# A change to a kernel

A Trainium2 kernel in raw Bass. Each change is traced through the code before it is run; then its result is given, and at the end why.

## The inputs

From the reference program:

~~~python
kernel_name = 'mk_seq_preln_d1_jaxref_r8_c4ad2c'
~~~

The reference program's inputs, by name, type and shape:

~~~text
L0_attn_x: float32 [8, 512, 128]
L0_attn_Wq: float32 [128, 16, 64]
L0_attn_bq: float32 [16, 64]
L0_attn_Wk: float32 [128, 16, 64]
L0_attn_bk: float32 [16, 64]
L0_attn_Wv: float32 [128, 16, 64]
L0_attn_bv: float32 [16, 64]
L0_attn_Wo: float32 [16, 64, 128]
L0_attn_bo: float32 [128]
L0_attn_gamma: float32 [128]
L0_attn_beta: float32 [128]
L0_ffn_router_w: float32 [64, 128]
L0_ffn_e_bias: float32 [64]
L0_ffn_Wg: float32 [64, 128, 64]
L0_ffn_Wu: float32 [64, 128, 64]
L0_ffn_Wd: float32 [64, 64, 128]
L0_ffn_SWg: float32 [128, 128]
L0_ffn_SWu: float32 [128, 128]
L0_ffn_SWd: float32 [128, 128]
~~~

## The kernel

This version passes the check below. Parts that the changes do not touch are left out, as marked.

~~~python
from contextlib import ExitStack
import concourse.bass as bass
from concourse import mybir
P = 128
F32 = mybir.dt.float32
F16 = mybir.dt.float16
BF16 = mybir.dt.bfloat16
ALU = mybir.AluOpType
ACT = mybir.ActivationFunctionType
AX = mybir.AxisListType
B, S, D = 8, 512, 128
H, K = 16, 64
HP = H // 2
PAIRS = B * HP
QT = S // P
TOK = B * S
NT = TOK // P
E, G, TOPG, TOPK = 64, 8, 4, 8
# ... lines 19 to 58 left out
def layer(nc, x, Wq, bq, Wk, bk, Wv, bv, Wo, bo, gamma, beta, router_w, e_bias,
          Wg, Wu, Wd, SWg, SWu, SWd, out):
    with ExitStack() as ctx:
        def sem(name):
            return ctx.enter_context(nc.semaphore(name))
        ARENA = 53200
        arena = ctx.enter_context(nc.sbuf_tensor("arena", [P, ARENA], F32))
        top = [0]
        def take(words, at=None):
            if at is None:
                at = top[0]
                top[0] += words
                assert top[0] <= ARENA, top[0]
            return arena[:, at:at + words]
        def f16(ap):
            return ap.bitcast(F16)
        xn = take(NT * D).rearrange("p (t d) -> p t d", t=NT)
        xT_hi_at, xT_lo_at = top[0], top[0] + TOK // 2
# ... lines 77 to 87 left out
        wq_hi, wq_lo, wk_hi, wk_lo, wv_hi, wv_lo = (
# ... lines 89 to 99 left out
        numlo_at = top[0]
# ... lines 101 to 111 left out
        raw_q, raw_k = (take(H * K, num_at + i * H * K) for i in range(2))
# ... lines 113 to 117 left out
        stat = take(8 * NT).rearrange("p (k t) -> p k t", k=8)
# ... lines 119 to 145 left out
        xin.append(tiles4(take(S)))
        for ring in (fT_hi, fT_lo):
            ring.append(f16(take(S // 2)))
        top[0] = stack_at + 2 * 2 * 4 * S // 2
        coef_rows.append(take(S)[0:E, :])
        prod = take(2 * S).rearrange("p (r q) -> p r q", r=2)
        hid = take(6 * S, num_at).rearrange("p (r q) -> p r q", r=6)
        hid_hi, hid_lo = (f16(take(6 * S // 2)).rearrange("p (r q) -> p r q", r=6) for _ in range(2))
        ysb = take(S)
        assert top[0] <= stack_at + 4 * 2 * 4 * S // 2 + 2 * 4 * S // 2
        coef_hbm = [nc.dram_tensor(f"coef_rows{i}", (E, S), F32, kind="Internal").ap() for i in range(2)]
        bank = [ctx.enter_context(nc.psum_tensor(f"bank{i}", [P, 1024], F32)) for i in range(4)]
        ps8 = [bank[i // 2][:, (i % 2) * 512:(i % 2) * 512 + 512] for i in range(8)]
        ps_st = [ps8[0], ps8[1], ps8[2]]
        ps_ctx = ps8[3]
        ps_proj = ps8[6]
        ps_turn = ps8[7]
        ps_gate = [ps8[4], ps8[0], ps8[1]]
# ... lines 164 to 170 stand in the diff
        w_in = [sem("w_in0"), sem("w_in1")]
        w_hi_done = sem("w_hi_done")
        w_split = sem("w_split")
        dve_step = sem("dve_step")
        act_step = sem("act_step")
        bv_spread = sem("bv_spread")
        a_norm = sem("a_norm")
        a_shift = sem("a_shift")
# ... lines 179 to 184 left out
        a_rstd = sem("a_rstd")
        qk_proj = sem("qk_proj")
        qk_hi = sem("qk_hi")
        qk_lo = sem("qk_lo")
# ... lines 189 to 193 left out
        max_done = sem("max_done")
# ... lines 195 to 199 left out
        exp_done = sem("exp_done")
# ... lines 201 to 245 left out
        def bank_c(m):
            return ps_turn
# ... lines 248 to 251 left out
        def work(m):
            return work_0 if m == 0 else work_n
        def x2(m):
            return xn[:, m * QT:(m + 1) * QT, :]
        def sfc(m):
            return tiles4(halves(xf)[0] if m == 0 else sfc_n)
# ... lines 258 to 268 stand in the diff
            for p, s in pieces:
                run(p, p % HP, p // HP, (s,))
        def wait(eng, s, value):
            if isinstance(value, int) and value <= 0:
                return
            eng.wait_ge(s, value)
        def upto(value, most):
            return min(value, most) if isinstance(value, int) else value
        def valid(pair, off=0):
            return not isinstance(pair, int) or 0 <= pair + off < PAIRS
        def steps(run, eng):
            for p in range(-3, FIRST):
                run(p, p % UNROLL, p // HP)
            with eng.Fori(0, (LOOP_END - FIRST) // UNROLL) as i:
                for u in range(UNROLL):
                    run(i * UNROLL + (FIRST + u), (FIRST + u) % UNROLL, i + (FIRST + u) // HP)
            for p in range(LOOP_END, PAIRS):
                run(p, p % UNROLL, p // HP)
        def batch_of(u, batch, off):
            return (u + off) % HP, batch + (u + off) // HP
        def blocks(eng, run):
            for n in range(B):
                run(n, n % 2, n == B - 1)
        block = ctx.enter_context(nc.Block())
        @block.sync
        def _(sp):
            xv = x.rearrange("b (t p) d -> p (b t) d", p=P)
            def vector(dst, src, done):
                with nc.allow_non_contiguous_dma(reason="small vectors"):
                    sp.dma_start(dst, src.rearrange("h k -> (h k)").rearrange("(n p) -> p n", p=P)).then_inc(done, 16)
            sp.dma_start(xn[:, 0:QT, :], xv[:, 0:QT, :]).then_inc(in_x0, 16)
            sp.dma_start(raw_q, Wq.rearrange("d h k -> d (h k)")).then_inc(in_qk, 16)
# ... lines 301 to 307 stand in the diff
                             Wo.rearrange("h k d -> (h k) d").rearrange("(n p) d -> p n d", p=P)).then_inc(in_vo, 16)
            def load_rest():
                vector(bv_c, bv, in_rest)
                for dst, src in ((gamma_b, gamma), (beta_b, beta), (bo_b, bo), (ebias_b, e_bias)):
                    sp.dma_start(dst, src.partition_broadcast(P)).then_inc(in_rest, 16)
# ... lines 313 to 318 stand in the diff
                return slice(n, n + 1) if isinstance(n, int) else bass.ds(n, 1)
            def load_x(m, r):
                sp.dma_start(xin[r], xb[rows(m)].rearrange("o p t d -> p (o t) d")).then_inc(x_in[r], 16)
            def turn(p, u):
                if valid(p, -2):
                    sp.wait_ge(ctx_lo, p - 2 + 1)
                    wait(sp, y_ps, p - 4 + 1)
                    for dst, src in ((ctxT_hi, ctx_h), (ctxT_lo, ctx_l)):
                        sp.dma_start_transpose(dst[:, u % 2, :].rearrange("p (t q) -> p t q", t=QT),
                                               src).then_inc(turned[u % 2], 16)
            def spread(r, k):
                for h in range(2):
                    sp.dma_start(coef_b[h * EXPERT:(h + 1) * EXPERT, (k - 1) % 4, :],
                                 coef_hbm[r][2 * k - 2 + h:2 * k - 1 + h, :].broadcast_to([EXPERT, S])
                                 ).then_inc(coef_in[(k - 1) % 4], 16)
            def run(p, u, batch):
                t = p + 3
                if p == ROUTE_0 - 1:
                    sp.wait_ge(scores_t, 8 * (p - 1))
                    load_x(0, 0)
                if valid(t):
                    wait(sp, scores_t, 8 * p)
                    r, z, odd = (u + 3) % 4, (u + 3) % 2, (u + 3) % 2
                    sp.wait_ge(qk_lo, 2 * t + 2)
                    for h in range(2):
                        a = flat[h * K:(h + 1) * K, z, :, :]
                        high, low = stack[0:K, r, h, :, :], stack[K:P, r, h, :, :]
                        if h == 0:
                            sp.dma_start(high[:, Q1:Q2 + 1, :], a[:, ZQH:ZQH + 1, :].broadcast_to([K, 2, S])).then_inc(stacked[odd], 16)
                            sp.dma_start(high[:, K1:K2 + 1, :], a[:, ZKH:ZKL + 1, :]).then_inc(stacked[odd], 16)
                            sp.dma_start(low[:, Q1:K1 + 1:2, :], a[:, ZQL:ZKH + 1:2, :]).then_inc(stacked[odd], 16)
# ... lines 350 to 359 stand in the diff
                    sp.wait_ge(scores_t, 8 * (PAIRS - 2))
                    sp.wait_ge(coef_out, 16)
                    for k in (1, 2):
                        spread(0, k)
                turn(p, u)
                w = p + 2
                if u % 2 == 0 and (not isinstance(w, int) or 0 <= w < PAIRS):
                    v, vb = batch_of(u, batch, 2)
                    tile, r = vb * (HP // 2) + v // 2 + 1, (v // 2 + 1) % 2
                    wait(sp, w_split, tile - 1)
                    j = tile - 1
                    e2 = slice(2 * j, 2 * j + 2) if isinstance(j, int) else bass.ds(j * 2, 2)
                    for n, src in enumerate((Wg, Wu)):
                        sp.dma_start(w_raw[:, r, n, :].rearrange("p (e i) -> p e i", e=2),
                                     src[e2].rearrange("e h i -> h e i")).then_inc(w_in[r], 16)
                    sp.dma_start(w_raw[:, r, 2, :], Wd[e2].rearrange("e i h -> (e i) h")).then_inc(w_in[r], 16)
            for p in range(-3, PAIRS):
                run(p, p % HP, p // HP)
            def send(n, r):
                sp.wait_ge(out_ready, n + 1)
                sp.dma_start(ov[rows(n)].rearrange("o p t d -> p (o t) d"), x2(n)).then_inc(out_sent, 16)
            def run_block(n, r, last):
                if n > 0:
                    sp.wait_ge(coef_sb, n + 1)
                    sp.dma_start(coef_hbm[r], coef_rows[r]).then_inc(coef_out, 16)
                    sp.wait_ge(coef_out, n * 16 + 16)
                for k in range(1 if n > 0 else 3, TILES):
                    if k > 4:
                        sp.wait_ge(prod_done, n * TILES + (k - 3))
                    elif n > 0:
                        sp.wait_ge(prod_done, n * TILES + (k - 4))
# ... lines 391 to 400 left out
            blocks(sp, run_block)
            send(B - 1, (B - 1) % 2)
            sp.wait_ge(out_sent, 16 * B)
        @block.gpsimd
        def _(pool):
# ... lines 406 to 410 left out
            pool.memset(v_hi[:, :, :, :, K:K + 1], 1.0).then_inc(pool_const, 1)
            pool.memset(half_pow, -0.5).then_inc(pool_const, 1)
            pool.memset(half_pow_a, -0.5).then_inc(pool_const, 1)
            pool.wait_ge(pool_const, 6)
            pool.memset(negmax, 0.0).then_inc(negmax_zero, 1)
            def deviations(tiles, counted):
# ... lines 417 to 423 stand in the diff
            def constants():
                pool.memset(post_eps, POST_EPS).then_inc(pool_const, 1)
                pool.memset(ln_eps, LN_EPS).then_inc(pool_const, 1)
                pool.memset(minus_one, -1.0).then_inc(pool_const, 1)
                pool.wait_ge(pool_const, 9)
            def route(m, r, k):
                if k in (3, 8):
                    done = m * 2 + (1 if k == 3 else 2)
                    pool.wait_ge(c_var, QT * done)
                    pool.tensor_tensor(veps, mean_var[:, :, 1], post_eps if k == 3 else ln_eps, ALU.add).then_inc(rstd_pow, 1)
                    pool.tensor_tensor(nmean, mean_var[:, :, 0], minus_one, ALU.mult).then_inc(rstd_pow, 1)
                    pool.wait_ge(rstd_pow, 3 * done - 1)
                    pool.tensor_tensor(rstd, veps, half_pow, ALU.pow).then_inc(rstd_pow, 1)
                    pool.wait_ge(rstd_pow, 3 * done)
                    pool.tensor_tensor(shift, nmean, rstd, ALU.mult).then_inc(rstd_done, 1)
                if k == 5:
                    pool.wait_ge(scaled, m + 1)
                    pool.tensor_tensor(ya, ya, gamma_b.unsqueeze(1).broadcast_to([P, QT, D]), ALU.mult).then_inc(gained, 1)
# ... lines 442 to 453 left out
            def run(p, u, batch):
                def lo(s):
                    for h in range(2):
                        pool.wait_ge(exp_done, 8 * p + 2 * s + h + 1)
                        if s == 0 and h == 0:
                            wait(pool, ctx_ps, 2 * (p - 2) + 2)
# ... lines 460 to 462 left out
                def split_weights():
                    v, vb = batch_of(u - u % 2, batch, 2)
                    tile, half = vb * (HP // 2) + v // 2, vb * (HP // 4) + v // 4
                    dst = slice(tile, tile + 1) if isinstance(tile, int) else bass.ds(tile, 1)
                    raw = w_raw[:, v // 2 % 2:v // 2 % 2 + 1, :, :]
                    if u % 2 == 0:
                        pool.wait_ge(w_in[v // 2 % 2], (half + 1) * 48)
                        pool.wait_ge(pool_const, 6)
                        pool.tensor_copy(w_hi[:, dst, :, :], raw).then_inc(w_hi_done, 1)
                    else:
                        pool.wait_ge(w_hi_done, tile + 1)
                        pool.wait_ge(pool_const, 6)
                        pool.tensor_tensor(w_lo[:, dst, :, :], raw, w_hi[:, dst, :, :],
                                           ALU.subtract).then_inc(w_split, 1)
                for s in range(4):
                    if valid(p) and not (isinstance(p, int) and p == PAIRS - 1):
# ... lines 479 to 484 stand in the diff
                    split_weights()
            steps(run, pool)
            def tile(t, r):
                pool.wait_ge(hid_hi_done, t + 1)
                wait(pool, down_done, t - 5)
                for q in range(2):
                    at = slice(q * S // 2, (q + 1) * S // 2)
                    last = pool.tensor_tensor(hid_lo[:, r, at], hid[:, r, at], hid_hi[:, r, at], ALU.subtract)
                last.then_inc(hid_lo_done, 1)
            def run_block(n, r, last):
                for k in range(1, TILES if last else TILES + 1):
                    if not last:
                        for part in (POOL_N if n else POOL_1).get(k, ()):
# ... lines 498 to 502 left out
        def _(act):
            n_act = [0]
            def step(ins):
                ins.then_inc(act_step, 1)
                n_act[0] += 1
            act.wait_ge(pool_const, 3)
            step(nc.scalar.activation(ident16, ident, ACT.Copy))
            for r in range(4):
                for h in range(2):
# ... lines 512 to 536 stand in the diff
                                                    bias=stat[:, 7, at:at + 1], scale=stat[:, 1, at:at + 1])
                    if t == QT - 1:
                        last.then_inc(a_norm, 1)
# ... lines 540 to 545 stand in the diff
                    for t in ((0, 1) if k == 4 else (2, 3)):
                        last = nc.scalar.activation(ya[:, t, :], ya[:, t, :], ACT.Identity,
                                                    bias=shift[:, t:t + 1], scale=rstd[:, t:t + 1])
                    if k == 5:
                        last.then_inc(scaled, 1)
                if k in (9, 10):
                    act.wait_ge(rstd_done, m * 2 + 2)
                    for t in ((0, 1) if k == 9 else (2, 3)):
                        last = nc.scalar.activation(xf[:, t, :], x2(m)[:, t, :], ACT.Identity,
                                                    bias=shift[:, t:t + 1], scale=rstd[:, t:t + 1])
                    if k == 10:
                        last.then_inc(xf_done, 1)
                if k == 11:
                    act.wait_ge(tr_c, m + 1)
                    nc.scalar.activation(fT_hi[r], bank_c(m), ACT.Copy).then_inc(tr_c_hi, 1)
                if k == 14:
                    act.wait_ge(logits, m + 1)
                    rows = bank_c(m)[:, 0:QT * E].rearrange("p (t e) -> p t e", t=QT)
                    if m == 0:
                        nc.scalar.activation(scores(m), rows, ACT.Exp, scale=-1.0).then_inc(logit_exp, 1)
                    else:
                        nc.scalar.activation(scores(m), rows, ACT.Sigmoid).then_inc(sigm, 1)
                if k == 30:
                    act.wait_ge(coef_t, m + 1)
                    wait(act, coef_out, (m - 1) * 16)
                    nc.scalar.activation(coef_rows[r], bank_c(m)[0:E, :], ACT.Copy).then_inc(coef_sb, 1)
            def run(p, u, batch, slots=range(4)):
                t = p + 3
                def hi(which, n):
                    act.wait_ge(qk_proj, 2 * t + which + 1)
# ... lines 576 to 580 left out
                def exponential(j):
                    if not valid(p):
                        return
                    if j == 0:
                        wait(act, ctx_ps, 2 * (p - 2) + 2)
                    act.wait_ge(scores_t, 8 * p + j + 1)
                    nc.scalar.activation(num[:, u % 2, j // 2, j % 2, :], ps_st[ST_BANK[j]], ACT.Exp).then_inc(exp_done, 1)
                for s in slots:
                    if s == 0:
                        if isinstance(p, int) and p == 1:
                            act.wait_ge(dve_step, A_DONE)
# ... lines 592 to 595 left out
                    if s == 1:
                        exponential(2)
                        if valid(p, 1):
                            act.wait_ge(max_done, 4 * (p + 1) + 4)
                            wait(act, maxrow_ps, p)
                            if isinstance(p, int) and p < 1:
                                act.wait_ge(negmax_zero, 1)
                            nc.scalar.activation(negmax[:, :, K:K + 2], rmax[:, (u + 1) % 2, :, :], ACT.Copy,
                                                 bias=EXP_SHIFT / ROW_SCALE, scale=-1.0 / ROW_SCALE).then_inc(negmax_done, 1)
# ... lines 605 to 607 left out
                    if s == 2:
                        if valid(p, 1):
                            act.wait_ge(maxrow_ps, p + 1 + 1)
                            nc.scalar.activation(stack[K:K + 2, (u + 1) % 4, :, Q2, :],
                                                 ps_turn[K:K + 2, :].unsqueeze(1).broadcast_to([2, 2, S]),
                                                 ACT.Copy).then_inc(maxrow, 1)
                        exponential(4)
                        if valid(p, -2):
                            act.wait_ge(ctx_done, 2 * (p - 2) + 2)
                            wait(act, turned[(u + 1) % 2], 32 * ((p - 3) // 2 + 1) if isinstance(p, int)
                                 else batch * (HP // 2 * 32) + 32 * ((u - 3) // 2 + 1))
                            nc.scalar.activation(ctx_h, ctxn[:, u % 2, :, :].rearrange("p t c -> p (t c)"),
                                                 ACT.Copy).then_inc(ctx_hi, 1)
                        exponential(5)
                    if s == 3:
                        exponential(6)
                        if valid(p):
                            act.wait_ge(v_proj, p + 1)
                            wait(act, ctx_ps, 2 * (p - 2) + 2)
                            nc.scalar.activation(v_hi[:, u % 2, :, :, 0:K],
                                                 ps_proj.rearrange("p (t h c) -> p t h c", t=QT, h=2),
                                                 ACT.Copy).then_inc(v_hi_done, 1)
# ... lines 630 to 638 left out
            def hid_hi_tile(t, r):
                act.wait_ge(hid_done, t + 1)
                wait(act, down_done, t - 5)
                nc.scalar.activation(hid_hi[:, r, :], hid[:, r, :], ACT.Copy).then_inc(hid_hi_done, 1)
            def take_sum(n):
                act.wait_ge(down_done, (n + 1) * TILES)
                nc.scalar.activation(ysb, ps_down, ACT.Copy).then_inc(y_copied, 1)
            def run_block(n, r, last):
                for k in range(1, TILES if last else TILES + 1):
# ... lines 648 to 651 left out
                    if isinstance(n, int) and n == 0:
                        tail(run, ACT_TAIL.get(k, ()))
                    if not last:
                        for part in (ACT_N if n else ACT_1).get(k, ()):
# ... lines 656 to 661 left out
            take_sum(B - 1)
        @block.vector
        def _(dve):
            n_step = [0]
            def step(ins):
                ins.then_inc(dve_step, 1)
                n_step[0] += 1
                dve.wait_ge(dve_step, n_step[0])
# ... lines 670 to 676 stand in the diff
            def variance(t0, t1, expected):
                dve.wait_ge(dve_step, n_step[0])
                m0, m1, c0, c1 = (stats_a[:, t0:t1, i] for i in (1, 4, 2, 5))
                st = stat[:, :, t0:t1]
                step_no_wait(nc.vector.tensor_tensor(st[:, 2, :], m0, m1, ALU.add))
                step_no_wait(nc.vector.tensor_tensor(st[:, 3, :], m0, m1, ALU.subtract))
                step(nc.vector.tensor_tensor(st[:, 4, :], c0, c1, ALU.add))
                step_no_wait(nc.vector.tensor_scalar(st[:, 0, :], st[:, 2, :], 0.5, None, ALU.mult))
                step(nc.vector.scalar_tensor_tensor(out=st[:, 5, :], in0=st[:, 3, :], scalar=0.25,
                                                    in1=st[:, 3, :], op0=ALU.mult, op1=ALU.mult))
                step(nc.vector.scalar_tensor_tensor(out=st[:, 2, :], in0=st[:, 4, :], scalar=1.0 / D,
                                                    in1=st[:, 5, :], op0=ALU.mult, op1=ALU.add))
                step(nc.vector.tensor_scalar(st[:, 6, :], st[:, 2, :], LN_EPS, None, ALU.add))
                assert n_step[0] == expected, (n_step[0], expected)
            dve.wait_ge(in_x0, 16)
            statistics(0, QT)
            variance(0, QT, A_VAR0)
            dve.wait_ge(a_rstd, 1)
            for t in range(QT):
                step_no_wait(nc.vector.tensor_scalar(xn[:, t, :], xn[:, t, :], stat[:, 0, t:t + 1],
                                                     stat[:, 1, t:t + 1], ALU.subtract, ALU.mult))
# ... lines 698 to 731 stand in the diff
                if (p, s) == (0, 3):
# ... lines 733 to 742 stand in the diff
            def route(m, r, k, part=None):
                def own(ins):
                    ins.then_inc(route_step, 1)
                    n_route[0] += 1
                def settled():
                    dve.wait_ge(route_step, n_route[0])
# ... lines 749 to 753 left out
                tiles = slice(some[0], some[-1] + 1)
# ... lines 755 to 758 left out
                if k == 1:
                    if isinstance(m, int) and m == 0:
                        dve.wait_ge(scores_t, 8 * ROUTE_0)
                        dve.wait_ge(y_added, HP)
# ... lines 763 to 773 left out
                if k == 12:
                    dve.wait_ge(tr_c_hi, m + 1)
                    at = slice(some[0] * P, (some[-1] + 1) * P)
# ... lines 777 to 788 left out
                n4, n2, n1 = QT * G * 4, QT * G * 2, QT * G
# ... lines 790 to 852 left out
                if k == 28:
                    nc.vector.tensor_tensor(sfc(m), sfc(m), share.unsqueeze(2).broadcast_to([P, QT, E]), ALU.mult).then_inc(coef, 1)
            def run(p, u, batch, slots=range(4)):
                t = p + 3
                def row_max(pair, up, q):
                    if not valid(pair):
                        return
                    if q == 0:
                        wait(dve, negmax_done, pair - 1)
                    dve.wait_ge(max_scores, 4 * pair + q + 1)
                    nc.vector.tensor_reduce(rmax[:, up % 2, q, :], max_bank(pair, q).rearrange("p (h k) -> p h k", h=2),
                                            AX.X, ALU.max).then_inc(max_done, 1)
                def low(which):
                    if not valid(t):
                        return
                    n = batch_of(u, batch, 3)[0]
                    dve.wait_ge(qk_hi, 2 * t + which + 1)
                    nc.vector.scalar_tensor_tensor(out=flat[:, (u + 3) % 2, (ZQL, ZKL)[which], :], in0=proj_bank(t, which),
                                                   scalar=(bq8, bk_c)[which][:, n:n + 1],
                                                   in1=flat[:, (u + 3) % 2, (ZQH, ZKH)[which], :],
                                                   op0=ALU.add, op1=ALU.subtract).then_inc(qk_lo, 1)
                def normalise(h):
# ... lines 875 to 878 left out
                    if h == 0:
                        wait(dve, ctx_lo, p - 2)
                    dve.wait_ge(ctx_ps, 2 * (p - 1) + h + 1)
                    nc.vector.reciprocal(rden[:, h, :], c[:, :, K]).then_inc(rden_done, 1)
                    dve.wait_ge(rden_done, 2 * (p - 1) + h + 1)
                    nc.vector.tensor_tensor(ctxn[:, o, :, h * K:(h + 1) * K], c[:, :, 0:K],
                                            rden[:, h, :].unsqueeze(2).broadcast_to([P, QT, K]),
                                            ALU.mult).then_inc(ctx_done, 1)
                for s in slots:
                    if s == 0:
                        row_max(p + 1, u + 1, 2)
                        if isinstance(p, int) and p < 0:
                            row_max(p + 1, u + 1, 3)
                        if valid(p, -4):
                            _, b = batch_of(u, batch, -4)
                            dve.wait_ge(y_ps, p - 4 + 1)
                            wait(dve, y_added, p - 4)
                            dst = xn[:, bass.ds(b * QT, QT), :] if not isinstance(b, int) else xn[:, b * QT:b * QT + QT, :]
                            nc.vector.tensor_tensor(dst, ps_turn.rearrange("p (t d) -> p t d", t=QT), dst,
                                                    ALU.add).then_inc(y_added, 1)
                        for k, part in block_0_at(DVE_0, p, EARLY):
                            route(0, 0, k, part)
                        low(0)
                        if not isinstance(p, int) or p >= 0:
# ... lines 903 to 911 stand in the diff
                            nc.vector.tensor_tensor(ctx_l, ctxn[:, u % 2, :, :].rearrange("p t c -> p (t c)"),
                                                    ctx_h, ALU.subtract).then_inc(ctx_lo, 1)
                    if s == 3:
                        normalise(1)
                        if valid(p):
                            dve.wait_ge(v_hi_done, p + 1)
                            nc.vector.tensor_tensor(v_lo[:, u % 2, :, :, :],
                                                    ps_proj.rearrange("p (t h c) -> p t h c", t=QT, h=2),
                                                    v_hi[:, u % 2, :, :, 0:K], ALU.subtract).then_inc(v_lo_done, 1)
                    if isinstance(p, int) and p < FIRST:
                        rest_of_a(p, s)
                    if isinstance(p, int) and p == PAIRS - 1:
                        for h in range(2):
# ... lines 925 to 927 left out
                            nc.vector.tensor_tensor(num_lo[:, u % 2, s, h, :], num[:, u % 2, s, h, :],
                                                    num_hi[:, u % 2, s, h, :, 1], ALU.subtract).then_inc(lo_dve, 1)
# ... lines 930 to 932 left out
            def tile(n, r, k):
# ... lines 934 to 937 left out
                if k > 0:
                    j = k - 1
                    dve.wait_ge(coef_in[j % 4], n * (EP // 4 * 32) + (j // 4 + 1) * 32)
                    nc.vector.tensor_tensor(prod[:, i % 2, :], coef_b[:, j % 4, :], ps_up[i % 3],
                                            ALU.mult).then_inc(prod_done, 1)
# ... lines 943 to 946 left out
                wait(dve, hid_lo_done, t - 5)
                nc.vector.tensor_tensor(hid[:, i % 6, :], prod[:, i % 2, :], ps_gate[i % 3],
                                        ALU.mult).then_inc(hid_done, 1)
# ... lines 950 to 953 left out
            def run_block(n, r, last):
# ... lines 955 to 959 left out
                for k in range(1, TILES if last else TILES + 1):
# ... lines 961 to 967 left out
                    if not last:
                        for part in (DVE_N if n else DVE_1).get(k, ()):
# ... lines 970 to 973 left out
            add_sum(B - 1, (B - 1) % 2)
        @block.tensor
        def _(pe):
# ... lines 977 to 980 left out
                mm(out_, a_hi, b_lo, False, False)
                return mm(out_, a_lo, b_hi, False, stop)
            def transposes(n):
                wait(pe, a_norm, n)
                for t in range(QT):
# ... lines 986 to 996 stand in the diff
                        last = mm(ps8[3][:, 0:D], bv_rows[:, n, :], raw_o[:, n * D:(n + 1) * D], n == 0, n == HP - 1)
                    last.then_inc(bias_done, 1)
                if (p, s) in TURN_AT:
                    wait(pe, y_added, p - 3)
                    transposes(TURN_AT[p, s])
            pe.wait_ge(pool_const, 2)
            pe.wait_ge(dve_step, XN_READY)
            transposes(0)
            pe.wait_ge(dve_step, Q_READY)
            pe.wait_ge(tr_a_lo, 1)
            def tokens(pair, off=0, n=S):
                at = pair // HP * S + off
                return xT_hi[:, at:at + n], xT_lo[:, at:at + n]
# ... lines 1010 to 1034 left out
            def gate_up(n, r, k):
# ... lines 1036 to 1038 left out
                if isinstance(n, int) and n == 0 and k == TILES - 1:
                    pe.wait_ge(w_split, TILES)
                wait(pe, hid_done, t - 2)
                product(ps_gate[i % 3], w_hi[:, k, 0, :], w_lo[:, k, 0, :], fT_hi[r], fT_lo[r]).then_inc(g_ps, 1)
                wait(pe, prod_done, t - 2)
                product(ps_up[i % 3], w_hi[:, k, 1, :], w_lo[:, k, 1, :], fT_hi[r], fT_lo[r]).then_inc(u_ps, 1)
            def run(p, u, batch, slots=range(4)):
                t = p + 3
                def maxima(pair, up, q0):
                    if not valid(pair):
                        return
                    if q0 == 0:
                        half = (p + 2) // 2 if isinstance(p, int) else batch * (HP // 2) + (u + 2) // 2
# ... lines 1052 to 1058 stand in the diff
                                pe.wait_ge(max_done, 4 * pair + (1 if q0 else 0))
                        else:
                            pe.wait_ge(max_done, 4 * pair + q0)
                        for h in range(2):
                            st = stack[h * K:(h + 1) * K, up % 4, h, :, :]
                            last = mm(max_bank(pair, q)[:, h * S:(h + 1) * S], st[:, Q1, q * P:(q + 1) * P], st[:, K1, :], True, True)
                        last.then_inc(max_scores, 1)
                def scores(j):
                    if not valid(p):
                        return
                    if j == 0:
                        pe.wait_ge(maxrow, p + 1)
                        wait(pe, exp_done, 8 * p)
                    elif j in (1, 2):
                        if valid(p, 1):
                            pe.wait_ge(max_done, 4 * (p + 1) + 3)
                        else:
                            pe.wait_ge(exp_done, 8 * p + j - 3)
                    elif j in (5, 6):
                        if valid(p, 2):
                            pe.wait_ge(max_done, 4 * (p + 2) + 1)
# ... lines 1080 to 1083 left out
                    ks, h = slice(j // 2 * P, (j // 2 + 1) * P), j % 2
                    o = ps_st[ST_BANK[j]]
                    st = stack[:, u % 4, h, :, :]
                    mm(o, st[:, K1, ks], st[:, Q1, :], True, False)
                    mm(o, st[0:K + 2, K2, ks], st[0:K + 2, Q2, :], False, True).then_inc(scores_t, 1)
                def project(which):
                    if not valid(t):
                        return
                    n, _ = batch_of(u, batch, 3)
# ... lines 1093 to 1103 stand in the diff
                    if not valid(p, -1):
                        return
                    h, q0, o = s // 2, 2 * (s % 2), (u + 1) % 2
                    if q0 == 0:
                        wait(pe, ctx_done, 2 * (p - 1) + h)
                    if s == 0:
                        pe.wait_ge(v_lo_done, p)
                    if p == 1 and s == 0:
                        pe.wait_ge(dve_step, A_DONE)
                    for k in range(QT):
# ... lines 1114 to 1118 left out
                        for q in (q0, q0 + 1):
                            qs = slice(q * P, (q + 1) * P)
# ... lines 1121 to 1126 left out
                for s in slots:
# ... lines 1128 to 1138 left out
                    if s == 2:
                        maxima(p + 2, u + 2, 0)
                        if valid(p, 1):
                            wait(pe, y_added, p - 4 + 1)
                            pe.wait_ge(negmax_done, p + 1 + 1)
                            if (p, 0) in TURN_AT:
                                pe.wait_ge(tr_a_lo, TURN_AT[p, 0] + 1)
# ... lines 1146 to 1155 left out
                    if s == 3:
                        scores(6)
                        if valid(p):
                            n, _ = batch_of(u, batch, 0)
                            if p == 0:
                                pe.wait_ge(dve_step, V_READY)
                            pe.wait_ge(qk_lo, upto(2 * t + 2, 2 * PAIRS))
# ... lines 1163 to 1168 left out
                        if valid(p, -3):
                            n, _ = batch_of(u, batch, -3)
                            wait(pe, y_added, p - 4 + 1)
# ... lines 1172 to 1184 left out
                    if (p, s) == (PAIRS - 1, 1):
                        pe.wait_ge(w_split, 1)
                        pe.wait_ge(max_done, 4 * PAIRS)
# ... lines 1188 to 1190 left out
            def down(n, r, k):
# ... lines 1192 to 1195 left out
                if k == 0:
                    wait(pe, y_copied, n)
# ... lines 1198 to 1206 left out
            def run_block(n, r, last):
                for k in range(1, TILES if last else TILES + 1):
# ... lines 1209 to 1211 left out
                    if isinstance(n, int) and n == 0:
                        tail(run, PE_TAIL.get(k, ()))
                    if not last:
                        for part in (PE_N if n else PE_1).get(k, ()):
# ... lines 1216 to 1219 left out
            for k in range(1, 5):
                if k == 2:
                    pe.wait_ge(v_lo_done, PAIRS)
                gate_up(0, 0, k)
                tail(run, PE_TAIL_UP.get(k, ()))
            pe.wait_ge(ctx_done, 2 * PAIRS)
            down(0, 0, 0)
            blocks(pe, run_block)
A_VAR0 = QT + 7
# ... lines 1229 to 1244 stand in the diff
    import numpy as np
    import concourse.bacc as bacc
    from concourse.bass_utils import run_bass_kernel_spmd
    nc = bacc.Bacc("TRN2", target_bir_lowering=False, num_devices=1)
    arrays, args = {}, []
    for name in ["L0_attn_" + n for n in _INS] + ["L0_ffn_" + n for n in _FFN]:
# ... lines 1251 to 1253 left out
    out = nc.dram_tensor("out_0", (B, S, D), F32, kind="ExternalOutput").ap()
# ... lines 1255 to 1257 left out
~~~

## The check

Each version is built for the chip and then run in the instruction-level simulator with its race detector on. The run must end, and the outputs must be finite and agree with the reference within bounds. A version can fail by a data race, a semaphore race, a deadlock, NaN or inf, wrong values, a read of memory that it has not written, or a refusal by the build. The simulator fills memory that was never written with NaN and refuses most reads of bytes that still belong to an earlier tile.

## Change 1, to the kernel above

~~~diff
--- before.py
+++ after.py
@@ -164,7 +164,7 @@
         ps_up = [ps8[5], ps8[2], ps8[6]]
         ps_down = ps8[3]
         in_x0 = sem("in_x0")
-        in_x = sem("in_x")
+        in_x = [sem("in_x_near"), sem("in_x_far")]
         in_qk = sem("in_qk")
         in_vo = sem("in_vo")
         in_rest = sem("in_rest")
@@ -258,11 +258,9 @@
         def scores(m):
             return tiles4(halves(xin[0])[0] if m == 0 else scores_n)
         def max_bank(pair, q):
-            if isinstance(pair, int) and pair == 0:
-                return (bank[0], bank[2], bank[1], bank[0])[q]
             return (bank[0], bank[2])[q % 2]
         def proj_bank(t, which):
-            return ps8[1] if isinstance(t, int) and (t, which) == (0, 1) else ps_proj
+            return {(0, 1): ps8[1], (1, 0): ps_turn, (1, 1): ps8[2]}.get((t, which), ps_proj) if isinstance(t, int) else ps_proj
         def block_0_at(parts, p, s):
             return parts.get((p, s), ()) if isinstance(p, int) else ()
         def tail(run, pieces):
@@ -301,7 +299,8 @@
             sp.dma_start(raw_k, Wk.rearrange("d h k -> d (h k)")).then_inc(in_qk, 16)
             vector(bq8, bq, in_qk)
             vector(bk_c, bk, in_qk)
-            sp.dma_start(xn[:, QT:, :], xv[:, QT:, :]).then_inc(in_x, 16)
+            def load_later_x(t0, t1, done):
+                sp.dma_start(xn[:, t0:t1, :], xv[:, t0:t1, :]).then_inc(done, 16)
             def load_vo():
                 sp.dma_start(raw_v, Wv.rearrange("d h k -> d (h k)")).then_inc(in_vo, 16)
                 sp.dma_start(raw_o.rearrange("p (n c) -> p n c", n=HP),
@@ -313,6 +312,8 @@
                 sp.dma_start(router_raw[0:E, :], router_w).then_inc(in_rest, 16)
                 for n, src in enumerate((SWg, SWu, SWd)):
                     sp.dma_start(w_raw[:, 0, n, :], src).then_inc(w_in[0], 16)
+            load_vo()
+            load_rest()
             xb = x.rearrange("b (t p) d -> b p t d", p=P)
             ov = out.rearrange("b (t p) d -> b p t d", p=P)
             def rows(n):
@@ -350,10 +351,10 @@
                         else:
                             sp.dma_start(high, a).then_inc(stacked[odd], 16)
                             sp.dma_start(low[:, Q1:K1 + 1:2, :], a[:, ZQH:ZKH + 1, :]).then_inc(stacked[odd], 16)
-                if p == -3:
-                    load_vo()
                 if p == -2:
-                    load_rest()
+                    load_later_x(QT, NT // 2, in_x[0])
+                if p == -1:
+                    load_later_x(NT // 2, NT, in_x[1])
                 if p == PAIRS - 1:
                     sp.wait_ge(coef_sb, 1)
                     sp.dma_start(coef_hbm[0], coef_rows[0]).then_inc(coef_out, 16)
@@ -417,7 +418,6 @@
                 pool.wait_ge(dve_step, counted)
                 pool.tensor_tensor(stat[:, 1, tiles], stat[:, 6, tiles], half_pow_a[:, tiles], ALU.pow).then_inc(a_rstd, 1)
             deviations(slice(0, QT), A_VAR0)
-            deviations(slice(QT, NT), A_VAR1)
             pool.wait_ge(in_rest, 6 * 16)
             for n in range(HP):
                 pool.tensor_copy(bv_rows[:, n, :], bv_c[:, n:n + 1].broadcast_to([P, P])).then_inc(bv_spread, 1)
@@ -479,6 +479,9 @@
                         lo(s)
                     if isinstance(p, int) and (p, s) == (ROUTE_0, 1):
                         constants()
+                    if s == 1 and isinstance(p, int) and (p + 1, 0) in TURN_AT:
+                        n = TURN_AT[p + 1, 0]
+                        deviations(slice(n * QT, (n + 1) * QT), A_VAR1)
                     for k in block_0_at(POOL_0, p, s):
                         route(0, 0, k)
                 if not isinstance(p, int) or -2 <= p - u % 2 < PAIRS:
@@ -512,25 +515,28 @@
                     step(nc.scalar.activation(stack[K:K + 2, r, h, K2, :], row_scale[K:K + 2, :], ACT.Copy,
                                               scale=ident[K:K + 2, K + h:K + h + 1]))
             act.wait_ge(in_qk, 4 * 16)
-            step(nc.scalar.activation(wq_hi, raw_q.rearrange("p (n c) -> p n c", n=HP), ACT.Copy, scale=K ** -0.5))
-            step(nc.scalar.activation(wk_hi, raw_k.rearrange("p (n c) -> p n c", n=HP), ACT.Copy))
+            def weights_qk_hi(n0, n1):
+                for dst, raw, scale in ((wq_hi, raw_q, K ** -0.5), (wk_hi, raw_k, 1.0)):
+                    step(nc.scalar.activation(dst[:, n0:n1, :], raw.rearrange("p (n c) -> p n c", n=HP)[:, n0:n1, :],
+                                              ACT.Copy, scale=scale))
+            weights_qk_hi(0, 2)
             assert n_act[0] == ACT_QK
             def hi_block(n):
                 act.wait_ge(tr_a, n + 1)
                 nc.scalar.activation(xT_hi[:, n * S:(n + 1) * S], ps_turn if n else ps8[0], ACT.Copy).then_inc(tr_a_hi, 1)
             def rest_of_a(p, s):
-                if (p, s) == (-1, 1):
+                if (p, s) == (-2, 1):
                     act.wait_ge(in_vo, 2 * 16)
                     step(nc.scalar.activation(wv_hi, raw_v.rearrange("p (n c) -> p n c", n=HP), ACT.Copy))
                     step(nc.scalar.activation(wo_hi, raw_o.rearrange("p (n c) -> p n c", n=HP), ACT.Copy))
                     assert n_act[0] == ACT_VO
-                if (p, s) == (0, 1):
+                if (p, s) == (-1, 0):
                     act.wait_ge(router_t, 1)
                     step(nc.scalar.activation(router_hi, ps8[3][:, 0:E], ACT.Copy))
                     assert n_act[0] == ACT_REST
                 if (p, s) in NORM_AT:
-                    act.wait_ge(a_shift, 1)
                     n, tiles = NORM_AT[p, s]
+                    act.wait_ge(a_shift, n)
                     for t in tiles:
                         at = n * QT + t
                         last = nc.scalar.activation(xn[:, at, :], xn[:, at, :], ACT.Identity,
@@ -540,6 +546,8 @@
                 if (p, s) in TURN_AT:
                     hi_block(TURN_AT[p, s])
             hi_block(0)
+            weights_qk_hi(2, HP)
+            assert n_act[0] == ACT_QK_ALL
             def route(m, r, k):
                 if k in (4, 5):
                     act.wait_ge(rstd_done, m * 2 + 1)
@@ -670,7 +678,7 @@
             def step_no_wait(ins):
                 ins.then_inc(dve_step, 1)
                 n_step[0] += 1
-            stats_a = take(NT * 6, numlo_at).rearrange("p (t k) -> p t k", k=6)
+            stats_a = take(NT * 6, xT_hi_at + (B - 1) * S // 2).rearrange("p (t k) -> p t k", k=6)
             def statistics(t0, t1):
                 for t in range(t0, t1):
                     step_no_wait(nc.vector.bn_stats(stats_a[:, t, :], xn[:, t, :]))
@@ -698,34 +706,39 @@
             assert n_step[0] == XN_READY, n_step[0]
             dve.wait_ge(in_qk, 4 * 16)
             step_no_wait(nc.vector.tensor_scalar(bq8, bq8, K ** -0.5, None, ALU.mult))
-            def weights_lo(dst, hi_, raw, scale=1.0):
+            def weights_lo(dst, hi_, raw, scale=1.0, n0=0, n1=HP):
                 step_no_wait(nc.vector.scalar_tensor_tensor(
-                    out=dst, in0=raw.rearrange("p (n c) -> p n c", n=HP), scalar=scale, in1=hi_,
-                    op0=ALU.mult, op1=ALU.subtract))
+                    out=dst[:, n0:n1, :], in0=raw.rearrange("p (n c) -> p n c", n=HP)[:, n0:n1, :], scalar=scale,
+                    in1=hi_[:, n0:n1, :], op0=ALU.mult, op1=ALU.subtract))
             def lo_block(n):
                 dve.wait_ge(tr_a_hi, n + 1)
                 nc.vector.tensor_tensor(xT_lo[:, n * S:(n + 1) * S], ps_turn if n else ps8[0], xT_hi[:, n * S:(n + 1) * S],
                                         ALU.subtract).then_inc(tr_a_lo, 1)
             dve.wait_ge(act_step, ACT_QK - 1)
-            weights_lo(wq_lo, wq_hi, raw_q, K ** -0.5)
+            weights_lo(wq_lo, wq_hi, raw_q, K ** -0.5, 0, 2)
             assert n_step[0] == Q_READY, n_step[0]
+            dve.wait_ge(act_step, ACT_QK)
+            weights_lo(wk_lo, wk_hi, raw_k, 1.0, 0, 2)
+            assert n_step[0] == QK_READY, n_step[0]
             lo_block(0)
-            dve.wait_ge(act_step, ACT_QK)
-            weights_lo(wk_lo, wk_hi, raw_k)
-            assert n_step[0] == QK_READY, n_step[0]
+            dve.wait_ge(act_step, ACT_QK_ALL - 1)
+            weights_lo(wq_lo, wq_hi, raw_q, K ** -0.5, 2, HP)
+            dve.wait_ge(act_step, ACT_QK_ALL)
+            weights_lo(wk_lo, wk_hi, raw_k, 1.0, 2, HP)
+            assert n_step[0] == W_READY, n_step[0]
             def rest_of_a(p, s):
                 if (p, s) in STATS_AT:
-                    dve.wait_ge(in_x, 16)
+                    dve.wait_ge(in_x[0 if STATS_AT[p, s][1] <= NT // 2 else 1], 16)
                     statistics(*STATS_AT[p, s])
+                if (p, s) == (2, 2):
+                    variance(QT, NT, A_VAR1)
                 if (p, s) == (-2, 1):
-                    variance(QT, NT, A_VAR1)
-                if (p, s) == (-1, 2):
-                    dve.wait_ge(act_step, ACT_VO)
+                    dve.wait_ge(act_step, ACT_VO - 1)
                     weights_lo(wv_lo, wv_hi, raw_v)
                     assert n_step[0] == V_READY, n_step[0]
-                if (p, s) == (-1, 3):
+                    dve.wait_ge(act_step, ACT_VO)
                     weights_lo(wo_lo, wo_hi, raw_o)
-                if (p, s) == (0, 2):
+                if (p, s) == (-1, 2):
                     dve.wait_ge(act_step, ACT_REST)
                     step_no_wait(nc.vector.tensor_tensor(router_lo, ps8[3][:, 0:E], router_hi, ALU.subtract))
                     assert n_step[0] == ROUTER_READY, n_step[0]
@@ -733,10 +746,12 @@
                     dve.wait_ge(bias_done, 1)
                     step_no_wait(nc.vector.tensor_tensor(attn_bias, ps8[3][:, 0:D], bo_b, ALU.add))
                     assert n_step[0] == A_DONE, n_step[0]
-                if (p, s) == (0, 3):
-                    dve.wait_ge(a_rstd, 2)
-                    nc.vector.scalar_tensor_tensor(out=stat[:, 7, QT:], in0=stat[:, 0, QT:], scalar=-1.0,
-                                                   in1=stat[:, 1, QT:], op0=ALU.mult, op1=ALU.mult).then_inc(a_shift, 1)
+                if s == 2 and (p + 1, 0) in TURN_AT:
+                    n = TURN_AT[p + 1, 0]
+                    at = slice(n * QT, (n + 1) * QT)
+                    dve.wait_ge(a_rstd, n + 1)
+                    nc.vector.scalar_tensor_tensor(out=stat[:, 7, at], in0=stat[:, 0, at], scalar=-1.0,
+                                                   in1=stat[:, 1, at], op0=ALU.mult, op1=ALU.mult).then_inc(a_shift, 1)
                 if (p, s) in TURN_AT:
                     lo_block(TURN_AT[p, s])
             n_route = [0]
@@ -903,9 +918,12 @@
                             row_max(p + 1, u + 1, 3)
                     if s == 1:
                         normalise(0)
+                        if isinstance(p, int) and p == -2:
+                            low(1)
                     if s == 2:
                         row_max(p + 2, u + 2, 0)
-                        low(1)
+                        if not isinstance(p, int) or p != -2:
+                            low(1)
                         row_max(p + 2, u + 2, 1)
                         if valid(p, -2):
                             dve.wait_ge(ctx_hi, p - 2 + 1)
@@ -986,11 +1004,10 @@
                     last = nc.tensor.transpose((ps_turn if n else ps8[0])[:, t * P:(t + 1) * P], xn[:, n * QT + t, :], ident)
                 last.then_inc(tr_a, 1)
             def rest_of_a(p, s):
-                if (p, s) == (0, 1):
+                if (p, s) == (-2, 3):
                     pe.wait_ge(in_rest, 6 * 16)
-                    pe.wait_ge(max_done, 3)
                     nc.tensor.transpose(ps8[3][:, 0:E], router_raw[0:E, :], ident[0:E, 0:E]).then_inc(router_t, 1)
-                if (p, s) == (0, 3):
+                if (p, s) == (-1, 3):
                     pe.wait_ge(dve_step, ROUTER_READY)
                     pe.wait_ge(bv_spread, HP)
                     for n in range(HP):
@@ -1052,7 +1069,7 @@
                         pe.wait_ge(stacked[up % 2], 80 * (half + 1))
                     for q in (q0, q0 + 1):
                         if pair == 0:
-                            wait(pe, max_done, q - 2)
+                            wait(pe, max_done, q - 1)
                         elif q == q0:
                             wait(pe, exp_done, 8 * p - 1 if q0 else 8 * p + 3)
                             if p <= 0:
@@ -1093,11 +1110,14 @@
                     wh, wl = ((wq_hi, wq_lo), (wk_hi, wk_lo))[which]
                     if which == 0:
                         wait(pe, v_lo_done, p)
-                        if not valid(p, -1):
-                            wait(pe, qk_lo, 2 * t)
+                        if t == 2:
+                            pe.wait_ge(qk_lo, 1)
+                            pe.wait_ge(dve_step, W_READY)
+                        elif t > 2 and not valid(p, -1):
+                            pe.wait_ge(qk_lo, 2 * t)
                     elif t == 0:
                         pe.wait_ge(dve_step, QK_READY)
-                    else:
+                    elif t > 1:
                         pe.wait_ge(qk_lo, 2 * t + 1)
                     product(proj_bank(t, which), wh[:, n, :], wl[:, n, :], *tokens(t)).then_inc(qk_proj, 1)
                 def context(s):
@@ -1229,16 +1249,18 @@
 XN_READY = A_VAR0 + QT
 Q_READY = XN_READY + 2
 QK_READY = XN_READY + 3
-A_VAR1 = QK_READY + NT - QT + 7
-V_READY = A_VAR1 + 1
-ROUTER_READY = A_VAR1 + 3
-A_DONE = A_VAR1 + 4
+W_READY = XN_READY + 5
+V_READY = W_READY + 1
+ROUTER_READY = W_READY + 3
+A_DONE = ROUTER_READY + 12 + 1
+A_VAR1 = A_DONE + 16 + 7
 ACT_QK = 1 + 8 + 2
-ACT_VO = ACT_QK + 2
-ACT_REST = ACT_QK + 3
-STATS_AT = {(-3, 2): (QT, 14), (-3, 3): (14, 20), (-2, 0): (20, 26), (-2, 1): (26, NT)}
-TURN_AT = {(n + n // 2 + 1, 0): n for n in range(1, B)}
-NORM_AT = {(n + n // 2, 3): (n, range(QT)) for n in range(1, B)}
+ACT_QK_ALL = ACT_QK + 2
+ACT_VO = ACT_QK_ALL + 2
+ACT_REST = ACT_VO + 1
+STATS_AT = {(0, 0): (QT, 10), (0, 2): (10, 16), (1, 0): (16, 22), (1, 2): (22, 27), (2, 0): (27, NT)}
+TURN_AT = {(4, 0): 1, (5, 0): 2, (6, 0): 3, (7, 0): 4, (9, 0): 5, (10, 0): 6, (11, 0): 7}
+NORM_AT = {(p - 1, 3): (n, range(QT)) for (p, _), n in TURN_AT.items()}
 _INS = ["x", "Wq", "bq", "Wk", "bk", "Wv", "bv", "Wo", "bo", "gamma", "beta"]
 _FFN = ["router_w", "e_bias", "Wg", "Wu", "Wd", "SWg", "SWu", "SWd"]
 def kernel(**inputs):
~~~

### Trace

1. Hunks in order.
- `in_x` becomes two semaphores.
- `max_bank` loses its pair 0 case. `proj_bank` sends t=0/K to ps8[1], t=1/Q to `ps_turn` (ps8[7]) and t=1/K to ps8[2].
- SP: `load_vo` and `load_rest` run at once; later x loads in two parts at p=-2 and p=-1.
- Pool: `deviations` runs per batch at s=1 before each TURN_AT.
- ACT: q/k weights split into head pairs 0-1 and 2-7; vo, router and norm steps move.
- DVE: `stats_a` moves to the tail of `xT_hi`; the low halves split; statistics run at p=0..2, variance at (2,2); `a_shift` per batch; `low(1)` earlier at p=-2.
- PE: router transpose at (-2,3), bias at (-1,3); waits on `max_done` and `qk_lo` change. Constants change.

2. `in_x`: tiles 4..15 increment `in_x[0]`, tiles 16..31 `in_x[1]`, one DMA each, waited at 16. STATS_AT ranges (4,10) and (10,16) end at or below 16 and use the first. (16,22), (22,27) and (27,32) use the second. Every tile read is covered by its own full count.

3. Pair 0 maxima: q=0 uses bank[0], q=1 bank[2], q=2 bank[0], q=3 bank[2]. The wait is `max_done >= q - 1`: q=2 waits for 1 (reader of q=0 done), q=3 for 2. Pair 1 then starts at p=-1, s=2, where `4 * pair + 0` = 4 covers all four readers of pair 0. Its second half waits for 5 and then 6, the readers of its q=0 and q=1. The reuse distance of two matches the new waits.

4. Does pair 0 overwrite ps8[0] or ps8[1] while they are read? ps8[0] held transposes(0), and PE waited `tr_a_lo >= 1`. ps8[1] held K of t=0; maxima wait on `stacked`, whose DMAs follow SP's `qk_lo >= 2`. Both reads are complete by then.

5. t=1 writes `ps_turn` and ps8[2] with no wait on `qk_lo`. Neither has an earlier printed use: the first other write of `ps_turn` is the row-max turn at p=-1, s=2. At t=2 PE waits `qk_lo >= 1` before overwriting `ps_proj`, where only Q of t=0 sat: enough. K of t=2 waits for 5, which also covers both reads of t=1 (values 3 and 4). Does the row-max turn into `ps_turn` come after `low(0)` of t=1? It waits `negmax_done >= 1`, which follows `max_done >= 4`, which DVE raises after `low(0)`. Score use of ps8[2] at p=0 follows `qk_lo >= 5`. At t=3, p=0, the wait is 6; at t=4 `valid(p, -1)` holds and the `v_lo_done` wait stands as before.

6. Weights. Act steps: 1 + 8 + 2 = 11 = ACT_QK, then 13, 15, 16. DVE from XN_READY: bq8 1, wq_lo 2 (Q_READY), wk_lo 3 (QK_READY), remaining two 5 (W_READY). t=0 and t=1 use head pairs 0 and 1, covered by Q_READY and QK_READY; t=2 uses head pair 2 and waits W_READY, which covers both q and k. Can this lock? ACT does `hi_block(0)` after its first two steps, needing only PE's transposes(0), issued before PE's Q_READY wait. DVE's `lo_block(0)` needs that, then ACT_QK_ALL, which ACT reaches without any later DVE step. No cycle.

7. DVE counts onward: V at W_READY+1, wo +2, router +3 at (-1,2). Statistics (0,0) give 6 and (0,2) give 6, then the bias step at (0,3): ROUTER_READY + 13 = A_DONE. Then 6+5+5 = 16, plus variance's seven steps at (2,2): A_VAR1. The 28 statistics are all issued before (2,2), and `variance` starts with a wait on `dve_step`. The asserts hold.

8. `stats_a` at `xT_hi_at + 7*256` takes 192 of the last block's 256 words. Block 7 is written by ACT at (11,0), after `tr_a`, `a_norm`, `a_shift` and so after variance. Earlier token reads touch blocks below 7. Old `numlo_at` would have been reused from p=0, so the move is consistent.

9. `load_vo` without the former wait: could `raw_v` or `raw_o` share bytes with `raw_q` or `raw_k`? Their placement is left out. `raw_q`, `raw_k` fill num_at words 0..2047, in num's first buffer. `raw_o` was formerly read by PE at (0,3), after first-buffer exponentials began at p=0, and ACT waits A_DONE at p=1 before filling the second buffer, so `raw_o` at least is not in the first one. The rest of the placement, and that of `load_rest`'s targets, stays unseen. Their counts hold: `in_vo` 2*16, `in_rest` 6*16, `w_in[0]` 48.

10. ps8[3]: router transpose at (-2,3) no longer shares with pair 0's maxima, so dropping `max_done >= 3` leaves nothing unguarded. ACT reads at (-1,0), DVE subtracts at (-1,2) after ACT_REST, PE's bias waits ROUTER_READY, DVE adds at (0,3) after `bias_done`, and context at p=1 waits A_DONE. PE at (-1,3) needs DVE (-1,2), whose maxima PE issued at (-1,2) already. This chain closes.

11. Batch norms: Pool at p=3, s=1 waits A_VAR1 and raises `a_rstd` to 2; DVE at (3,2) waits n+1=2 and raises `a_shift` to 1; ACT at (3,3) waits 1 and raises `a_norm` to 1; PE at (4,0) waits 1. For n=7: Pool (10,1), 8; 7; 7; PE (11,0). Could Pool's `lo(1)` at p=3 hang DVE (3,2)? It needs exponentials 0..3 of p=3; printed score waits for these reach `max_done` 19, which DVE raises at (3,0). Lines 1080-1083 are out, but the later scores' printed wait is DVE's `row_max` of pair 5 in s=2, ahead of `rest_of_a`. No cycle is visible.

12. Is block 1 ready in time? First use is t=8 at p=5; the turn is at p=4. `ps_turn` there waits `y_added >= 1`, raised by DVE at (4,0) before its `lo_block`, and the row-max turn at s=2 waits `tr_a_lo`. Consecutive turns at 4 to 7 repeat this with values 1 to 4.

13. `low(1)` at (-2,1) waits `qk_hi >= 4`. ACT at p=-2 has no printed DVE wait past `low(0)`, and PE's pair 0 maxima q=0,1 wait for no `max_done`. Moving it earlier blocks nothing printed.

14. No fault was found. The riskiest new access is the t=1 projection in `ps_turn` and ps8[2], closed by `qk_lo >= 5` at t=2 and by `negmax_done`. The residual doubt is the unseen placement of the buffers that SP now loads early. The forecast is a pass.

Verdict before the run: it passes the check (chance of passing: 81 in 100).

### Result

The version passed the check. It also gave the right result on a Trainium2 chip.

## Why change 1 passed

A near version failed with a data race:

~~~text
RaceCondition: Single-core race (core 0)
WRITE(arena) without proper synchronization with prior op WRITE(arena) which is Pool instruction #24, but this WRITE is only synchronized with Pool instructions through #21.
Prior Instruction I-1741 :  PL TensorTensor wait:S[exp_done]>=1 out=[dt.float16@arena_set+90312:[[106400, 128], [1, 512]]] in=[dt.float32@arena_set+36964:[[53200, 128], [1, 512]], dt.bfloat16@arena_set+73929:[[106400, 128], [2, 512]]] op=AluOpType.subtract 
Current Instruction I-8169 : DVE BNStats wait:S[in_x_near]>=16 out=[dt.float32@arena_set+45180:[[53200, 128], [1, 6]]] in=[dt.float32@arena_set+512:[[53200, 128], [1, 128]]]  update:S[dve_step]++1
~~~

From that version to this one:

~~~diff
--- before.py
+++ after.py
@@ -679,5 +679,5 @@
                 ins.then_inc(dve_step, 1)
                 n_step[0] += 1
-            stats_a = take(NT * 6, numlo_at).rearrange("p (t k) -> p t k", k=6)
+            stats_a = take(NT * 6, xT_hi_at + (B - 1) * S // 2).rearrange("p (t k) -> p t k", k=6)
             def statistics(t0, t1):
                 for t in range(t0, t1):
~~~

Postponing the statistics was the danger. `STATS_AT` now starts at `(0, 0)`, while Pool's `lo` at p=0 already writes `num_lo`.

With scratch at `numlo_at`, the near version raced. Pool writes 512 float16 from 90312, which is words 45156 to 45411. DVE's `BNStats` writes six words from 45180, inside that range. The step of 24 words is tile 4 at six words each, and its input at 512 is tile 4 of `xn`. The BNStats waits only on `in_x_near`; the message says it is synchronized with Pool only through #21, and the Pool write is #24.

`take(NT * 6, xT_hi_at + (B - 1) * S // 2)` puts the 192 words inside the 256 words of `xT_hi` block 7. That block is written last: `variance(QT, NT, A_VAR1)`, then `a_rstd`, `a_shift`, `a_norm`, the transposes at p=11 and `tr_a` precede ACT's copy. Projections before that read lower blocks.

In the starting kernel the old address was safe: statistics ended by p=-2, and Pool itself passed `pool.wait_ge(dve_step, counted)` with A_VAR1 before any `lo`.

The deciding rule, from the message: two writes to the same bytes by two different engines need waits that order them; here the DMA arrival `in_x_near` does not order DVE against Pool.

The trace in hindsight. Step 8 decided it: it gives 192 of 256 words, orders block 7's copy after variance, and says the old `numlo_at` "would have been reused from p=0", exactly the near version's race. Step 14 instead ranks the t=1 projection banks as riskiest; no printed run tests that ranking.



Step 9 rests on left-out placement: that `raw_o` lies outside num's first buffer is an inference. Steps 11 and 13 lean on left-out score and `hi` lines, and say "printed" or "visible". The pass settles the doubt over early `load_vo` and `load_rest` for the simulator, and the result was also right on a chip.

To carry over. When a computation that uses borrowed scratch is moved later, find who next writes those bytes and check that a wait orders that writer against the new time, as here for `stats_a` against Pool's `lo`.
